# A change to a kernel

A Trainium2 kernel in raw Bass. Each change is traced through the code before it is run; then its result is given, and at the end why.

## The inputs

From the reference program:

~~~python
kernel_name = 'mk_gnn_resnorm_d1_gnn_r32_6c48cc'
~~~

The reference program's inputs, by name, type and shape:

~~~text
x: float32 [3125, 128]
src: int32 [100000]
dst: int32 [100000]
L0_gnn_Wq: float32 [2, 128, 128]
L0_gnn_bq: float32 [2, 128]
L0_gnn_Wk: float32 [2, 128, 128]
L0_gnn_bk: float32 [2, 128]
L0_gnn_Wv: float32 [2, 128, 128]
L0_gnn_bv: float32 [2, 128]
L0_gnn_Wo: float32 [2, 128, 128]
L0_gnn_bo: float32 [2, 128]
L0_gnn_Wpos: float32 [2, 128, 128]
L0_gnn_bpos: float32 [2, 128]
L0_gnn_Wdeg: float32 [2, 1, 128]
L0_gnn_bdeg: float32 [2, 128]
L0_gnn_ln1_g: float32 [2, 128]
L0_gnn_ln1_b: float32 [2, 128]
L0_gnn_ln2_g: float32 [2, 128]
L0_gnn_ln2_b: float32 [2, 128]
L0_gnn_W1: float32 [2, 128, 512]
L0_gnn_b1: float32 [2, 512]
L0_gnn_W2: float32 [2, 512, 128]
L0_gnn_b2: float32 [2, 128]
~~~

## The kernel

This version passes the check below. Parts that the changes do not touch are left out, as marked.

~~~python
import math
import numpy as np
import concourse.bass as bass
from concourse import mybir
from contextlib import ExitStack
F32 = mybir.dt.float32
BF16 = mybir.dt.bfloat16
I32 = mybir.dt.int32
ALU = mybir.AluOpType
ACT = mybir.ActivationFunctionType
AX = mybir.AxisListType
N, E, D, H, L, FF = 3125, 100000, 128, 8, 2, 512
HD = D // H
P = 128
NT = -(-N // P)
NLAST = N - (NT - 1) * P
GC = 8
GE = GC * P
WHOLE = E // GE
SECOND = GE // 2
FIRST = E - WHOLE * GE - SECOND
# ... lines 22 to 29 stand in the diff
FC = FF // P
LO = 64
HI = -(-N // (2 * LO)) * 2
# ... lines 33 to 37 left out
HOTS = 3
# ... lines 39 to 47 left out
FIRST_SLOT, SLOT_END = 18, 42
NSLOT = SLOT_END - FIRST_SLOT
# ... lines 50 to 53 left out
SCALE = float(HD) ** 0.5
# ... lines 55 to 61 left out
assert 2 * SLOT_END % TURN == 0 and 2 * SLOT_END + 10 < NG and 2 * FIRST_SLOT % TURN_OF_DVE == 0 and 2 * SLOT_END % TURN_OF_DVE == 0 and 2 * PAD >= NSLOT and NT % UN == 0 and 0 < FIRST <= SECOND and HB % 2 == 0 and ER < EC and NG % SLOTS == 3
def gnn_program(nc, x_d, src_d, dst_d, W, out_d):
    ctx = ExitStack()
    with ctx:
        def sb(name, shape, dt=F32):
            return ctx.enter_context(nc.sbuf_tensor(name, shape, dt))
        def sem(name):
            return ctx.enter_context(nc.semaphore(name))
        def spread(ap, axis, n):
            new = ap.unsqueeze(axis)
            shape = list(new.shape)
            shape[axis] = n
            return new.broadcast_to(shape)
        def sems(name, n=L):
            return [sem(f"{name}{i}") for i in range(n)]
        x = sb("x", [P, NT, D])
        qkv = sb("qkv", [P, NT, 3 * D])
        q_parts = sb("q_parts", [P, NT, 3 * D], BF16)
# ... lines 80 to 86 stand in the diff
        dist = sb("dist", [P, GE], BF16)
        hotT = sb("hotT", [P, 2, GE], BF16)
        hot = sb("hot", [P, 2, GC, P])
        prod = sb("prod", [P, GE])
        dots = sb("dots", [P, GC * H])
        not_nan = sb("not_nan", [P, GC * H])
        clipped = sb("clipped", [P, GC * H])
        att = sb("att", [P, GC * H])
        msg = sb("msg", [P, 2, GC, MW])
# ... lines 96 to 100 left out
        lane_row = sb("lane_row", [P, P])
        neg_base = sb("neg_base", [P, NT])
        neg_node = sb("neg_node", [P, NT])
# ... lines 104 to 146 left out
        src_i, dst_i, src_f, dst_f, dst_back = row_buf(0, I32), row_buf(1, I32), row_buf(2), row_buf(6), row_buf(7)
# ... lines 148 to 157 left out
        def carve(at, *shape):
            names = " ".join(f"d{k}" for k in range(len(shape)))
            sizes = {f"d{k}": n for k, n in enumerate(shape)}
            return qf[:, at:at + math.prod(shape)].rearrange(f"p ({names}) -> p {names}", **sizes)
# ... lines 162 to 164 left out
        count_bufs = [kv_flat[:, 3 * GE + i * EC:3 * GE + (i + 1) * EC] for i in range(3)]
        lo_i, hi_i = (buf.bitcast(I32) for buf in count_bufs[0:2])
        src_lo = count_bufs[2].bitcast(BF16).rearrange("p (c two) -> p c two", two=2)
        src_hi = hotT[:, :, :].rearrange("p b e -> p (b e)")[:, 0:2 * EC].rearrange("p (c two) -> p c two", two=2)
        src_ci = prod[:, 0:EC].bitcast(I32)
        zT_all = acc[:, :, 0:D]
        self_dots, self_ok, self_clip, self_scores = (
            msg[:, 0, :, :].rearrange("p c n -> p (c n)")[:, k * NT * H:(k + 1) * NT * H] for k in range(4))
        hid_slot = sb("hid_slot", [P, FF])
        ag, agT, x2, x3, z1T, z2, z2T = ([one[:, :]] for one in one_of_each.values())
        z1 = [z[:, 0, :]]
        x2_of = [x2[0], x2_odd[:, :]]
        hid = [hid_slot[:, :]]
# ... lines 178 to 185 stand in the diff
        kv_first = ([ps[:, kv_banks[t // 2], t % 2 * 2 * D:(t % 2 + 1) * 2 * D] for t in range(EARLY_KV)] +
                    [ps[:, kv_banks[(t - EARLY_KV + 4) % 6], 0:2 * D] for t in range(EARLY_KV, NT)])
# ... lines 188 to 199 stand in the diff
        consts = sem("consts")
        src_in = sem("src_in")
        edges_in = sem("edges_in")
# ... lines 203 to 206 left out
        chain = sem("chain")
        src_rows = sem("src_rows")
        rows_T = sem("rows_T")
# ... lines 210 to 216 stand in the diff
        pair_ps = sem("pair_ps")
        tab_ready = sem("tab_ready")
        sq_ready = sem("sq_ready")
        sq_sum = sem("sq_sum")
        deg_sd = sem("deg_sd")
        f_ps = sem("f_ps")
# ... lines 223 to 247 left out
        kv_in = [sems(f"kv_in{l}_", SLOTS) for l in range(L)]
        dist_done = sems("dist_done")
# ... lines 250 to 255 left out
        exp_done = sems("exp_done")
        msg_done = sems("msg_done")
# ... lines 258 to 290 left out
        numbers_read = sem("numbers_read")
        h_part = sems("h_part")
        hid_part = sems("hid_part")
# ... lines 294 to 300 stand in the diff
            read = {}
            def word(d):
                if d not in read:
                    w = eng.value_load(pair_tab[0:1, bass.ds(base + d + 2, 1)], min_val=0, max_val=MAXPAIRS * WORD + WORD - 1)
                    least = 0 if isinstance(base, int) and base + d < 0 else 1
                    read[d] = (eng.snap((w >> WORD_BITS).with_bounds(min_val=least, max_val=MAXPAIRS)),
                               eng.snap((w & (WORD - 1)).with_bounds(min_val=1, max_val=MAXPAIRS + TOFF)))
                return read[d]
# ... lines 309 to 311 left out
        def after(eng, semaphore, n):
            if not isinstance(n, int) or n > 0:
                eng.wait_ge(semaphore, n)
        def chunks_of(g):
            return -(-edges_of(g)[1] // P) if isinstance(g, int) else GC
# ... lines 317 to 322 stand in the diff
            return g // 2 - FIRST_SLOT
        def slot_tile(eng, j):
# ... lines 325 to 329 left out
        def settle(eng):
            eng.wait_ge(consts, NCONST)
# ... lines 332 to 342 left out
        def at(t):
            return bass.ds(t, 1)
# ... lines 345 to 347 left out
        def _(sp):
            sp.dma_start(src_ci[:, 0:ER], src_d[0:P * ER].rearrange("(p c) -> p c", c=ER)).then_inc(src_in, 16)
            sp.wait_ge(pad_clear, 1)
            sp.dma_start(src_ci[0:EREST, ER:ER + 1], src_d[P * ER:E].rearrange("(p c) -> p c", c=1)).then_inc(src_in, 16)
            for rows, d in ((src_i, src_d), (dst_i, dst_d)):
                sp.dma_start(rows[3:NG, :], d[FIRST + SECOND + GE:E].rearrange("(g e) -> g e", e=GE)).then_inc(edges_in, 16)
            sp.wait_ge(rows_clear, 2)
            for rows, d in ((src_i, src_d), (dst_i, dst_d)):
                sp.dma_start(rows[2:3, :], d[FIRST + SECOND:FIRST + SECOND + GE].rearrange("(g e) -> g e", g=1)).then_inc(edges_in, 16)
                sp.dma_start(rows[1:2, 0:SECOND], d[FIRST:FIRST + SECOND].rearrange("(g e) -> g e", g=1)).then_inc(edges_in, 16)
                sp.dma_start(rows[0:1, 0:FIRST], d[0:FIRST].rearrange("(g e) -> g e", g=1)).then_inc(edges_in, 16)
            for l in range(L):
                after(sp, f_done, l)
                def load(to, what, done=raw_in):
                    sp.dma_start(to, what).then_inc(done[l], 16)
# ... lines 363 to 372 left out
            for l in range(L):
                load(wo[:, l, :], W["Wo"][l], kept_in)
# ... lines 375 to 380 stand in the diff
                sp.dma_start(table[:, a:b, :], qkv[:, a:b, D:3 * D]).then_inc(tab_out, 16)
            sp.wait_ge(tab_ready, 1)
            for l in range(L):
                def store(t, s):
                    if l < L - 1:
                        to = kv_tab[l + 1][t * P:(t + 1) * P, :] if isinstance(t, int) else kv_tab[l + 1][bass.ds(t * P, P), :]
                        sp.dma_start(to, qkv[:, at(t), D:3 * D].rearrange("p o d -> p (o d)")).then_inc(row_out[l], 16)
                    else:
                        to = out_d[t * P:(t + 1) * P, :] if isinstance(t, int) else out_tab[bass.ds(t * P, P), :]
                        sp.dma_start(to, z2[s]).then_inc(row_out[l], 16)
                def stored(n):
                    if not isinstance(n, int) or n > 0:
                        wait_for_number(sp, row_out[l], 16 * n)
                def ready(n):
                    wait_for_number(sp, next_done if l < L - 1 else z2_done[l], n)
# ... lines 396 to 406 stand in the diff
                        ready(n + 1)
                        stored(n)
                        store(slot_tile(sp, n), 0)
                start = tail_start(sp)
                with sp.If(start < NT - TAIL):
                    with sp.Fori(start, NT - TAIL) as done:
                        n = early_number(sp, done)
                        ready(n + 1)
                        stored(n)
                        store(early_tile(sp, done), 0)
                n = tail_number(sp)
                stored(n)
                if l == L - 1:
                    sp.dma_start(out_d[P:N, :], out_tab[P:N, :]).then_inc(tab_out, 16)
                ready(n + 1)
                store(0, 0)
                if l == L - 1:
                    stored(n + TAIL)
                    sp.wait_ge(tab_out, 16 * NU + 16)
        @block.gpsimd
        def _(pool):
# ... lines 428 to 430 left out
            pool.memset(ident[:, :], 0.0).then_inc(consts, 1)
            pool.wait_ge(consts, 1)
            pool.affine_select(out=ident[:, :], in_=ident[:, :], compare_op=ALU.not_equal, fill=1.0, base=0,
                               pattern=[[-1, P]], channel_multiplier=1).then_inc(consts, 1)
            pool.memset(ones[:, :], 1.0).then_inc(consts, 1)
            pool.memset(shared[:, :], 1.0 / P).then_inc(consts, 1)
            pool.memset(is_node[:, :], 1.0).then_inc(consts, 1)
            pool.memset(zeros[:, :], 0.0).then_inc(consts, 1)
            pool.wait_ge(consts, 6)
            nc.gpsimd.tensor_tensor(centre[:, :], ident[:, :], shared[:, :], ALU.subtract).then_inc(consts, 1)
            pool.affine_select(out=is_node[:, :], in_=is_node[:, :], compare_op=ALU.is_ge, fill=0.0, base=N - 1,
                               pattern=[[-P, NT]], channel_multiplier=-1).then_inc(consts, 1)
            pool.affine_select(out=opened_before[:, :], in_=ones[0:NG, 0:NG], compare_op=ALU.is_ge, fill=0.0, base=-NG,
                               pattern=[[1, NG]], channel_multiplier=1).then_inc(consts, 1)
            pool.memset(mirror[:, :], 0.0).then_inc(consts, 1)
            pool.wait_ge(consts, 10)
            pool.affine_select(out=mirror[:, :], in_=mirror[:, :], compare_op=ALU.not_equal, fill=1.0, base=1 - NG,
                               pattern=[[1, NG]], channel_multiplier=1).then_inc(consts, 1)
            pool.iota(neg_node[:, :], pattern=[[-P, NT]], base=0, channel_multiplier=-1,
                      allow_small_or_imprecise_dtypes=True).then_inc(consts, 1)
            pool.iota(lane_row[:, :], pattern=[[1, P]], base=0, channel_multiplier=0,
# ... lines 452 to 457 stand in the diff
                    pool.wait_ge(cols_read, 2)
                else:
                    pool.wait_ge(tab_ready, 1)
                    wait_for_number(pool, row_out[l - 1], 16 * (tail_number(pool) + TAIL))
                for g in range(NG):
# ... lines 463 to 465 left out
                    elif l == 0 and g == SLOTS - 1:
                        pool.wait_ge(npair_ready, 1)
                    for c in range(chunks_of(g)):
                        pool.indirect_dma_start(kv[:, u, c, :], None, kv_tab[l][:, :],
                                                bass.IndirectOffsetOnAxis(ap=src_idx[:, c, at(g)], axis=0)).then_inc(kv_in[l][u], 16)
        @block.scalar
        def _(act):
            links = [0]
            def link(ins):
                links[0] += 1
                ins.then_inc(act_chain, 1)
                act.wait_ge(act_chain, links[0])
            def stats_sd():
                act.wait_ge(mv_done, 3)
                nc.scalar.activation(sd[:, :], var[:, :], ACT.Sqrt, bias=eps_col[:, :]).then_inc(sd_done, 1)
            def normalise(t):
                after(act, tp_done, t - UN + 1)
                nc.scalar.activation(z[:, t % UN, :], x[:, t, :], ACT.Identity,
                                     bias=nmr[:, at(t)], scale=rstd[:, at(t)]).then_inc(z_done, 1)
# ... lines 485 to 487 left out
            act.wait_ge(edges_in, 128)
            act.wait_ge(rows_clear, 3)
# ... lines 490 to 495 stand in the diff
            nc.scalar.activation(dst_col[:, :, :].rearrange("p (b c) g -> p b (c g)", b=2), ps[:, 2:4, 0:4 * NG], ACT.Copy).then_inc(cols_read, 1)
            stats_sd()
            def fold_cols(l):
                act.wait_ge(f_ps, 3 * l + 1)
                nc.scalar.activation(posT, ps[:, 5, 0:P], ACT.Copy).then_inc(f_act, 1)
                link(nc.scalar.activation(cvec[:, 0:1], ps[:, 5, P:P + 1], ACT.Identity, bias=vecs[:, l, 4:5]))
                link(nc.scalar.activation(cvec[:, 1:2], cvec[:, 0:1], ACT.Identity, bias=vecs[:, l, 5:6]))
                nc.scalar.activation(c_bc, shared[:, :], ACT.Copy, scale=cvec[:, 1:2])
                nc.scalar.activation(wd_bc, ones[:, :], ACT.Copy, scale=vecs[:, l, 6:7]).then_inc(f_act, 1)
            def fold_scaled(l):
                act.wait_ge(f_ps, 3 * l + 2)
                nc.scalar.activation(w_scaled, ps[:, 6, 0:3 * D], ACT.Copy, scale=vecs[:, l, 0:1]).then_inc(f_act, 1)
            def fold_kept(l):
                act.wait_ge(f_ps, 3 * l + 3)
                nc.scalar.activation(wfold[:, l, :], ps[:, 7, 0:3 * D], ACT.Copy)
                nc.scalar.activation(degw[:, l, :], ps[:, 5, 0:3 * D], ACT.Copy)
                nc.scalar.activation(b1f[:, l, :], ps[:, 6, 0:FC], ACT.Copy)
                nc.scalar.activation(w1g[:, l, :], w1, ACT.Copy, scale=vecs[:, l, 2:3]).then_inc(f_done, 1)
# ... lines 514 to 519 left out
            for t in range(NT):
# ... lines 521 to 523 left out
                nc.scalar.activation(zT_all[:, t, :], tp_first[t % 2], ACT.Copy).then_inc(zT_done, 1)
            act.wait_ge(sq_sum, 1)
            nc.scalar.activation(dcol[:, 1:2], ps[:, 7, 0:1], ACT.Sqrt, scale=1.0 / (N - 1)).then_inc(deg_sd, 1)
            for l in range(L):
                def copy_agT(n, s, banks):
                    act.wait_ge(agT_ps[l], n + 1)
                    nc.scalar.activation(agT[s], banks["agT"], ACT.Copy).then_inc(agT_done[l], 1)
                def inverse_root(n, s, which, moments, log, scale):
# ... lines 532 to 534 left out
                    nc.scalar.activation(spot[:, s, which, 9:10], spot[:, s, which, 8:9], ACT.Exp, scale=-0.5).then_inc(scale, 1)
# ... lines 536 to 539 left out
                def copy_z1T(n, s, banks):
                    act.wait_ge(z1T_ps[l], n + 1)
                    nc.scalar.activation(z1T[s], banks["z1T"], ACT.Copy).then_inc(z1T_done[l], 1)
                def gelu(n, s, banks):
                    act.wait_ge(h_ps[l], n + 1)
                    for c in range(FC):
                        last = nc.scalar.activation(hid[s][:, c * P:(c + 1) * P], banks["h"][c], ACT.Gelu, bias=b1f[:, l, c:c + 1])
                    last.then_inc(h_done[l], 1)
                def copy_z2T(n, s, banks):
                    if l < L - 1:
                        act.wait_ge(z2T_ps, n + 1)
                        nc.scalar.activation(z2T[s], banks["z2T"], ACT.Identity, bias=1.0).then_inc(z2T_done, 1)
# ... lines 552 to 558 left out
                for i in range(NU):
# ... lines 560 to 562 left out
                    nc.scalar.activation(q_parts[:, tb, 0:D], qkv[:, tb, 0:D], ACT.Copy).then_inc(q_part[0], 1)
                for i in range(NU):
                    tb = slice(UN * i, UN * i + UN)
                    act.wait_ge(q_rest, l * NU + i + 1)
                    nc.scalar.activation(q_parts[:, tb, D:2 * D], acc[:, tb, 0:D], ACT.Copy).then_inc(q_part[1], 1)
                    if l == 0 and i < 2:
                        (fold_cols, fold_scaled)[i](1)
                act.sem_inc(hotT_used[l], 2)
# ... lines 571 to 584 stand in the diff
                def weights(u, g):
# ... lines 586 to 602 stand in the diff
                    if even and runs(slot, 2):
                        scale_x3(slot - 2, 0)
                    weights(u, g)
                    if odd and runs(slot, 0):
                        scale_x2(slot, 0)
                    if even and runs(slot, 1):
                        gelu_only()
                        gelu(slot - 1, 0, in_slot)
                    if even and runs(slot, 2):
                        copy_z2T(slot - 2, 0, in_slot)
                    if even and runs(slot, 0):
                        copy_agT(slot, 0, in_slot)
# ... lines 615 to 638 stand in the diff
                        n = early_number(act, done)
                        copy_agT(n, 0, in_slot)
                        scale_x2(n, 0)
# ... lines 642 to 651 left out
                for c in range(FC):
                    act.wait_ge(h_part[l], c + 1)
                    nc.scalar.activation(hid[0][:, c * P:(c + 1) * P], in_tail["h"][c], ACT.Gelu, bias=b1f[:, l, c:c + 1]).then_inc(hid_part[l], 1)
# ... lines 655 to 658 left out
        def _(dve):
            links = [0]
            def link(ins):
                links[0] += 1
                ins.then_inc(chain, 1)
                dve.wait_ge(chain, links[0])
            def tile_stats(t):
                nc.vector.bn_stats(stats[:, at(t), :], x[:, at(t), :]).then_inc(st_done, 1)
            def variance():
# ... lines 668 to 672 left out
                nc.vector.scalar_tensor_tensor(out=gap2[:, :], in0=half_gap[:, :], scalar=0.25, in1=half_gap[:, :],
                                               op0=ALU.mult, op1=ALU.mult).then_inc(mv_done, 1)
# ... lines 675 to 696 left out
            def hot_block(k):
                dve.wait_ge(hot_used, k + 1)
                for hots, parts, n in ((hot_lo, src_lo, LO), (hot_hi, src_hi, HI)):
                    last = nc.vector.tensor_tensor(hots[k % HOTS].rearrange("p c (n two) -> p c n two", two=2),
# ... lines 701 to 715 left out
            def slot_words_out():
# ... lines 717 to 734 left out
                last = slot_row[:, NSLOT:NSLOT + 1]
# ... lines 736 to 789 left out
            dve.wait_ge(tab_ready, 1)
            for l in range(L):
# ... lines 792 to 795 left out
                with blocks() as i:
# ... lines 797 to 800 left out
                    nc.vector.tensor_tensor(prod[:, 0:UN * D].rearrange("p (t d) -> p t d", d=D), qkv[:, tb, 0:D],
                                            qkv[:, tb, D:2 * D], ALU.mult).then_inc(self_prod, 1)
                    dve.wait_ge(q_part[0], l * NU + i + 1)
                    nc.vector.tensor_tensor(rest(tb), qkv[:, tb, 0:D], q_parts[:, tb, 0:D], ALU.subtract).then_inc(q_rest, 1)
                    dve.wait_ge(self_prod, l * NU + i + 1)
                    nc.vector.tensor_reduce(self_dots[:, bass.ds(UN * H * i, UN * H)],
                                            prod[:, 0:UN * D].rearrange("p (n d) -> p n d", d=HD), AX.X, ALU.add).then_inc(self_dot, 1)
                dve.wait_ge(self_dot, l * NU + NU + 1)
                nc.vector.tensor_tensor(self_ok, self_dots, self_dots, ALU.is_equal)
                nc.vector.tensor_scalar(self_clip, self_dots, CLIP * SCALE, -CLIP * SCALE, ALU.min, ALU.max).then_inc(self_mask, 1)
                dve.wait_ge(self_mask, l + 1)
                nc.vector.tensor_tensor(self_scores, self_clip, self_ok, ALU.mult).then_inc(self_att, 1)
                with blocks() as i:
                    tb = bass.ds(UN * i, UN)
                    dve.wait_ge(q_part[1], l * NU + i + 1)
                    nc.vector.tensor_tensor(q_parts[:, tb, 2 * D:3 * D], rest(tb), q_parts[:, tb, D:2 * D], ALU.subtract).then_inc(q_part[2], 1)
                dve.wait_ge(q_part[2], l * NU + NU)
                dve.wait_ge(self_exp, l + 1)
                with blocks() as i:
                    tb = bass.ds(UN * i, UN)
                    nc.vector.tensor_tensor(acc[:, tb, 0:D].rearrange("p t (h d) -> p t h d", d=HD),
                                            qkv[:, tb, 2 * D:3 * D].rearrange("p t (h d) -> p t h d", d=HD),
# ... lines 823 to 829 stand in the diff
                    dve.wait_ge(agg_done[l], end)
                    dve.wait_ge(evac_done[l], end + 1)
                    nc.vector.tensor_tensor(acc[:, at(t), :], acc[:, at(t), :],
                                            agg.unsqueeze(1), ALU.add).then_inc(evac_done[l], 1)
# ... lines 834 to 840 stand in the diff
                        with dve.Fori(a + 1, b) as pr:
                            dve.wait_ge(agg_done[l], pr)
# ... lines 843 to 845 left out
                def share_out(t, n, s):
                    nc.vector.reciprocal(rsum[:, s, :], acc[:, at(t), D:MW].rearrange("p o h -> p (o h)")).then_inc(rs_done[l], 1)
                    dve.wait_ge(rs_done[l], n + 1)
                    nc.vector.tensor_tensor(ag[s].rearrange("p (h d) -> p h d", d=HD),
                                            acc[:, at(t), 0:D].rearrange("p o (h d) -> p (o h) d", d=HD),
                                            spread(rsum[:, s, :], 2, HD), ALU.mult).then_inc(ag_done[l], 1)
# ... lines 852 to 858 left out
                def add_attention(t, n, s, banks, x2s):
                    dve.wait_ge(o_ps[l], n + 1)
                    nc.vector.tensor_tensor(x2s.unsqueeze(1), x_in_l[:, at(t), :], banks["o"].unsqueeze(1), ALU.add).then_inc(x2_sum[l], 1)
                    moments(n, s, 0, x2s, x2_sum[l], x2_stats[l], x2_moments[l])
                def normalise_x2(n, s, x2s):
                    dve.wait_ge(x2_scale[l], n + 1)
                    nc.vector.tensor_scalar(z1[s], x2s, spot[:, s, 0, 6:7], spot[:, s, 0, 9:10],
                                            ALU.subtract, ALU.mult).then_inc(z1_done[l], 1)
                def add_ffn(t, n, s, banks, x2s):
                    dve.wait_ge(y_ps[l], n + 1)
                    if l < L - 1:
                        nc.vector.tensor_tensor(x1[:, at(t), :], x2s.unsqueeze(1), banks["y"].unsqueeze(1), ALU.add).then_inc(x3_sum[l], 1)
                        moments(n, s, 1, x1[:, at(t), :].rearrange("p o d -> p (o d)"), x3_sum[l], x3_stats[l], x3_moments[l])
                    else:
                        nc.vector.tensor_tensor(x3[s], x2s, banks["y"], ALU.add).then_inc(x3_sum[l], 1)
                        dve.wait_ge(x3_sum[l], n + 1)
                        nc.vector.tensor_tensor(x3[s].unsqueeze(1), x3[s].unsqueeze(1), x[:, at(t), :], ALU.add).then_inc(x3_first, 1)
                        moments(n, s, 1, x3[s], x3_first, x3_stats[l], x3_moments[l])
                def normalise_x3(t, n, s, before=None):
# ... lines 878 to 880 left out
                    else:
                        source = x3[s].unsqueeze(1)
                        before = n if before is None else before
# ... lines 884 to 887 left out
                def next_row(t, n, s, banks, before=None):
                    if l < L - 1:
                        dve.wait_ge(next_ps, n + 1)
                        before = n if before is None else before
# ... lines 892 to 895 left out
                def edge_group(u, i, g, word, d, ahead=True, slot=None):
                    half = msg[:, u % 2, :, :]
                    b, shift = word(d)
                    even, odd = (slot is not None and u % 2 == k for k in (0, 1))
                    nch = chunks_of(g)
                    full, scores = nch * P, nch * H
                    a, last_shift = word(d - 1)
                    one_hot(u, g, tile_of(dve, a, shift), hot_done)
                    dve.wait_ge(kv_in[l][u], 16 * (GC * i + nch))
                    dve.wait_ge(hotT_used[l], b + 2)
                    nc.vector.tensor_tensor(prod[:, 0:full].rearrange("p (c d) -> p c d", d=D), kv[:, u, 0:nch, 0:D],
                                            qd[:, 0:full].rearrange("p (c d) -> p c d", d=D), ALU.mult).then_inc(prod_done[l], 1)
# ... lines 908 to 915 left out
                    nc.vector.tensor_reduce(dots[:, 0:scores], prod[:, 0:full].rearrange("p (n d) -> p n d", d=HD), AX.X, ALU.add).then_inc(dot_done[l], 1)
                    dve.wait_ge(dot_done[l], g + 1)
                    nc.vector.tensor_tensor(not_nan[:, 0:scores], dots[:, 0:scores], dots[:, 0:scores], ALU.is_equal).then_inc(hot_more[l], 1)
                    nc.vector.tensor_scalar(clipped[:, 0:scores], dots[:, 0:scores], CLIP * SCALE, -CLIP * SCALE, ALU.min, ALU.max).then_inc(mask_done[l], 1)
                    dve.wait_ge(mask_done[l], g + 1)
                    nc.vector.tensor_tensor(att[:, 0:scores], clipped[:, 0:scores], not_nan[:, 0:scores], ALU.mult).then_inc(att_done[l], 1)
# ... lines 922 to 927 left out
                    opened = isinstance(g, int) and g == 0
# ... lines 929 to 933 left out
                    if ahead:
                        word(d + 1)
# ... lines 936 to 942 stand in the diff
                        evacuate(a, last_shift)
                    if odd and runs(slot, 1):
# ... lines 945 to 948 left out
                for g in range(SLOTS):
                    edge_group(g, 0, g, word, g)
                with dve.Fori(1, 2 * FIRST_SLOT // SLOTS) as i:
                    word = pair_words(dve, SLOTS * i)
                    for u in range(SLOTS):
                        edge_group(u, i, SLOTS * i + u, word, u, ahead=u < SLOTS - 1)
                word = pair_words(dve, 0)
                for g in range(2 * FIRST_SLOT, 2 * FIRST_SLOT + TURN_OF_DVE):
                    edge_group(g % SLOTS, g // SLOTS, g, word, g, slot=slot_at(g))
                with dve.Fori(2 * FIRST_SLOT // TURN_OF_DVE + 1, 2 * SLOT_END // TURN_OF_DVE) as i:
                    word = pair_words(dve, TURN_OF_DVE * i)
                    number = dve.snap((TURN_OF_DVE // 2 * i - FIRST_SLOT).with_bounds(min_val=TURN_OF_DVE // 2, max_val=NSLOT - TURN_OF_DVE // 2))
# ... lines 961 to 1009 left out
        def _(pe):
            MM = nc.tensor.matmul
# ... lines 1012 to 1014 left out
            def count(k):
                pe.wait_ge(hot_ready, k + 1)
                for c in range(0, HB, 2):
                    last = MM(cnt, hot_lo[k % HOTS][:, c:c + 2, :], hot_hi[k % HOTS][:, c:c + 2, :], start=False, stop=True, skip_group_check=True)
                last.then_inc(hot_used, 1)
            def row_transposes():
                pe.wait_ge(src_rows, 2)
                pe.wait_ge(consts, NCONST)
                for which, bank in ((src_f, 0), (dst_f, 2)):
                    for c in range(GC):
                        last = MM(ps[:, bank + c // 4, (c % 4) * NG:(c % 4 + 1) * NG], which[:, c * P:(c + 1) * P], mirror[:, :], start=True, stop=True)
# ... lines 1026 to 1033 left out
            def fold_transpose(l):
# ... lines 1035 to 1037 left out
                for out, what in ((ps[:, 5, 0:P], ident[:, :]), (ps[:, 5, P:P + 1], vecs[:, l, 1:2])):
                    MM(out, wpos, what, start=True, stop=False)
                    last = MM(out, ident[:, :], what, start=False, stop=True)
# ... lines 1041 to 1052 left out
            def fold_hidden(l):
                for c in range(FC):
                    MM(ps[:, 6, c:c + 1], w1[:, c * P:(c + 1) * P], vecs[:, l, 3:4], start=True, stop=False)
                    last = MM(ps[:, 6, c:c + 1], b1_row[:, c * P:(c + 1) * P], ones[0:1, 0:1], start=False, stop=True)
# ... lines 1057 to 1086 left out
            for t in range(NT):
# ... lines 1088 to 1091 left out
                last = MM(q_first[t], zT_all[:, t, :], wfold[:, 0, 0:D], start=True, stop=True)
                if t % 4 == 3 or t == NT - 1:
                    last.then_inc(q_ps, 1)
# ... lines 1095 to 1097 left out
            for l in range(L):
# ... lines 1099 to 1105 left out
                def project_out(n, s, banks):
                    pe.wait_ge(agT_done[l], n + 1)
                    MM(banks["o"], agT[s], wo[:, l, :], start=True, stop=False)
                    MM(banks["o"], ones[0:1, :], bo_row[:, l, :], start=False, stop=True).then_inc(o_ps[l], 1)
# ... lines 1110 to 1112 left out
                def hidden(n, s, banks):
                    pe.wait_ge(z1T_done[l], n + 1)
                    for c in range(FC):
                        last = MM(banks["h"][c], w1g[:, l, c * P:(c + 1) * P], z1T[s], start=True, stop=True)
                    last.then_inc(h_ps[l], 1)
                def project_ffn(n, s, banks):
                    pe.wait_ge(h_done[l], n + 1)
                    for c in range(FC):
                        MM(banks["y"], hid[s][:, c * P:(c + 1) * P], w2[:, l, c, :], start=(c == 0), stop=False)
                    MM(banks["y"], ones[0:1, :], b2_row[:, l, :], start=False, stop=True).then_inc(y_ps[l], 1)
                def transpose_z2(n, s, banks):
                    if l < L - 1:
                        pe.wait_ge(z2_done[l], n + 1)
                        nc.tensor.transpose(banks["z2T"], z2[s], ident[:, :]).then_inc(z2T_ps, 1)
                def project_next(n, s, banks):
# ... lines 1128 to 1133 stand in the diff
                    def gather_pair(pr, first):
                        t = tile_of(pe, pr, shift)
                        pe.wait_ge(hotT_ready[l], pr + 2)
                        for c in range(chunks_of(g)):
                            for k in range(3):
                                last = MM(qd[:, c * P:(c + 1) * P], hotT[:, bass.ds(pr % 2, 1), c * P:(c + 1) * P],
                                          q_parts[:, at(t), k * D:(k + 1) * D], start=first and c % 4 == 0 and k == 0,
                                          stop=True, skip_group_check=True)
                        last.then_inc(hotT_used[l], 1)
# ... lines 1143 to 1146 left out
                def sum_pair(u, g, pr, first=False):
                    if first:
                        pe.wait_ge(hot_done[l], g + 1)
                    else:
                        pe.wait_ge(hot_more[l], pr + (1 if isinstance(g, int) and g == NG - 1 else 2))
                    pe.wait_ge(evac_done[l], pr + 2)
                    nch = chunks_of(g)
                    for c in range(nch):
                        last = MM(agg, hot[:, u % 2, c, :], msg[:, u % 2, c, :], start=(c == 0), stop=(c == nch - 1))
                        if first and c == 0:
                            last.then_inc(sum_begun[l], 1)
                    last.then_inc(agg_done[l], 1)
                def sum_further(u, g, a, b):
                    with pe.If(b > a + 1):
                        with pe.Fori(a + 1, b) as pr:
                            sum_pair(u, g, pr)
                def tail_biases():
# ... lines 1164 to 1173 stand in the diff
                        hidden(slot - 1, 0, in_slot)
                    if even and runs(slot, 2):
                        transpose_z2(slot - 2, 0, in_slot)
                    if even and runs(slot, 0):
                        transpose_ag(slot, 0, in_slot)
                    if not more:
                        tail_biases()
                    if isinstance(g, int) and g >= NG - 3 and more:
                        spare_products(10 if g == NG - 3 else 4, 6)
                    pe.wait_ge(msg_done[l], g + 1)
                    sum_pair(u, g, word(d - 1)[0], first=True)
                    if even and runs(slot, 1):
                        project_ffn(slot - 1, 0, in_slot)
                    if even and runs(slot, 0):
                        project_out(slot, 0, in_slot)
                    if even and runs(slot, 2):
                        project_next(slot - 2, 0, in_slot)
# ... lines 1191 to 1223 stand in the diff
                    with pe.Fori(start, NT - TAIL) as done:
                        n = early_number(pe, done)
                        for part in (transpose_ag, project_out, transpose_z1, hidden, project_ffn, transpose_z2, project_next):
# ... lines 1227 to 1230 left out
                MM(in_tail["o"], agT[0], wo[:, l, :], start=False, stop=True).then_inc(o_ps[l], 1)
# ... lines 1232 to 1235 left out
                for c in range(FC):
                    MM(in_tail["h"][c], w1g[:, l, c * P:(c + 1) * P], z1T[0], start=True, stop=True).then_inc(h_part[l], 1)
                for c in range(FC):
                    pe.wait_ge(hid_part[l], c + 1)
                    last = MM(in_tail["y"], hid[0][:, c * P:(c + 1) * P], w2[:, l, c, :], start=False, stop=(c == FC - 1))
                last.then_inc(y_ps[l], 1)
                if l < L - 1:
                    spare_products(6, 4)
                transpose_z2(n, 0, in_tail)
                if l < L - 1:
                    pe.wait_ge(z2T_done, n + 1)
                    MM(in_tail["kv"], z2T[0], wfold[:, l + 1, D:3 * D], start=True, stop=True).then_inc(tail_ps, 1)
                    MM(in_tail["q"], z2T[0], wfold[:, l + 1, 0:D], start=True, stop=True).then_inc(tail_ps, 1)
_WEIGHTS = ["Wq", "bq", "Wk", "bk", "Wv", "bv", "Wo", "bo", "Wpos", "bpos", "Wdeg", "bdeg",
            "ln1_g", "ln1_b", "ln2_g", "ln2_b", "W1", "b1", "W2", "b2"]
def kernel(**inputs):
# ... lines 1252 to 1257 left out
    def given(name):
        a = _np.ascontiguousarray(inputs[name])
        arrays[f"in_{name}"] = a
        return nc.dram_tensor(f"in_{name}", a.shape, _mybir.dt.from_np(a.dtype), kind="ExternalInput").ap()
# ... lines 1262 to 1267 left out
~~~

## The check

Each version is built for the chip and then run in the instruction-level simulator with its race detector on. The run must end, and the outputs must be finite and agree with the reference within bounds. A version can fail by a data race, a semaphore race, a deadlock, NaN or inf, wrong values, a read of memory that it has not written, or a refusal by the build. The simulator fills memory that was never written with NaN and refuses most reads of bytes that still belong to an earlier tile.

## Change 1, to the kernel above

~~~diff
--- before.py
+++ after.py
@@ -22,8 +22,8 @@
 NG = WHOLE + 2
 MW = D + H
 SLOTS = 4
-ROWS = 3
-TURN = 2 * ROWS
+ROWS = 4
+TURN = 6
 UN = 5
 TURN_OF_DVE = 4
 NU = NT // UN
@@ -80,7 +80,9 @@
         acc = sb("acc", [P, NT, MW])
         x1 = sb("x1", [P, NT, D])
         kv = sb("kv", [P, SLOTS, GC, 2 * D])
-        dst_rows = sb("dst_rows", [P, ROWS, GE], I32)
+        dst_parts = sb("dst_parts", [NG, 2, GE], BF16)
+        part_rows = sb("part_rows", [2, ROWS, GE], BF16)
+        both = sb("both", [2, P], BF16)
         dst_col = sb("dst_col", [P, GC, NG])
         src_idx = sb("src_idx", [P, GC, NG], I32)
         pair_tab = sb("pair_tab", [1, NG + 2], I32)
@@ -178,8 +180,7 @@
         ps = ctx.enter_context(nc.psum_tensor("ps", [P, 8, 512], F32))
         qd = ps[:, 0:2, :].rearrange("p b n -> p (b n)")
         agg = ps[:, 2, 0:MW]
-        lanes = ps[:, 3, 0:P]
-        shares = ps[:, 7, 0:GC * H].rearrange("p (c h) -> p c h", h=H)
+        spread_rows = ps[:, 3:5, :]
         cnt = ps[:, 4, 0:2 * HI]
         tp_first = [ps[:, u, 0:P] for u in range(2)]
         kv_banks = (2, 3, 5, 6, 0, 1)
@@ -188,12 +189,13 @@
         def bank(b, n):
             return ps[:, b, 0:n]
         in_slot = {"agT": bank(5, P), "o": bank(5, P), "z1T": bank(5, P), "h": [ps[:, 6, c * P:(c + 1) * P] for c in range(FC)],
-                   "y": bank(6, P), "z2T": bank(4, P), "qkv": bank(4, 3 * D)}
+                   "y": bank(6, P), "z2T": bank(7, P), "qkv": bank(7, 3 * D)}
         in_tail = {"agT": bank(7, P), "o": bank(1, P), "z1T": bank(7, P), "h": [bank(2 + c, P) for c in range(FC)],
                    "y": bank(0, P), "z2T": bank(7, P), "kv": bank(3, 2 * D), "q": bank(6, D)}
         q_first = [ps[:, t // 4 % 4, t % 4 * D:(t % 4 + 1) * D] for t in range(NT)]
         kv_tab = [nc.dram_tensor(f"kv_tab{l}", [NT * P, 2 * D], F32) for l in range(L)]
         out_tab = nc.dram_tensor("out_tab", [NT * P, D], F32)
+        part_tab = nc.dram_tensor("part_tab", [NG, 2, GE], BF16)
         pad_clear = sem("pad_clear")
         rows_clear = sem("rows_clear")
         refs_done = sem("refs_done")
@@ -210,7 +212,10 @@
         cols_read = sem("cols_read")
         hot_ready = sem("hot_ready")
         hot_used = sem("hot_used")
-        rows_in = [sems(f"rows_in{l}_", ROWS) for l in range(L)]
+        rows_in = sems("rows_in", ROWS)
+        rows_spread = sems("rows_spread")
+        parts_done = sem("parts_done")
+        parts_out = sem("parts_out")
         dst_away = sem("dst_away")
         ext_ready = sem("ext_ready")
         npair_ready = sem("npair_ready")
@@ -294,7 +299,7 @@
         tail_ps = sem("tail_ps")
         tail_q_done = sem("tail_q_done")
         block = ctx.enter_context(nc.Block())
-        NCONST = 14
+        NCONST = 15
         RAW_LOADS = 16
         KEPT_LOADS = 4
         def pair_words(eng, base):
@@ -317,6 +322,8 @@
         def edges_of(g):
             row = NG - 1 - g
             return ((0, FIRST), (FIRST, SECOND))[row] if row < 2 else (FIRST + SECOND + (row - 2) * GE, GE)
+        def rows_of_lane(r):
+            return (NG - 1 - r) // ROWS + 1
         def runs(slot, back):
             return slot is not None and (not isinstance(slot, int) or 0 <= slot - back < NSLOT)
         def slot_at(g):
@@ -375,6 +382,8 @@
                 load(w2[:, l, :, :], W["W2"][l].rearrange("(c p) n -> p c n", p=P), kept_in)
                 load(bo_row[:, l, :], W["bo"][l:l + 1, :], kept_in)
                 load(b2_row[:, l, :], W["b2"][l:l + 1, :], kept_in)
+            sp.wait_ge(parts_done, 2)
+            sp.dma_start(part_tab[:, :, :], dst_parts[:, :, :]).then_inc(parts_out, 16)
             table = kv_tab[0][:, :].rearrange("(t p) d -> p t d", p=P)
             for a, b in zip(TAB_PIECES, TAB_PIECES[1:]):
                 sp.wait_ge(kv_done, b)
@@ -396,11 +405,12 @@
                 for g in range(NG):
                     r = g % ROWS
                     if g >= ROWS:
-                        sp.wait_ge(exp_done[l], max(1, g - ROWS))
+                        sp.wait_ge(rows_spread[l], g - ROWS + 1)
                     elif l:
-                        sp.wait_ge(exp_done[l - 1], NG)
-                    first, n = edges_of(g)
-                    sp.dma_start(dst_rows[:, r, 0:n], dst_d[first:first + n].partition_broadcast(P)).then_inc(rows_in[l][r], 16)
+                        sp.wait_ge(rows_spread[l - 1], NG)
+                    elif g == 0:
+                        sp.wait_ge(parts_out, 16)
+                    sp.dma_start(part_rows[:, r, :], part_tab[NG - 1 - g, :, :]).then_inc(rows_in[r], 16)
                     k, step = divmod(g - 9, 2)
                     if step == 0 and FIRST_SLOT <= k < SLOT_END:
                         n = k - FIRST_SLOT
@@ -452,6 +462,9 @@
                       allow_small_or_imprecise_dtypes=True).then_inc(consts, 1)
             pool.iota(neg_base[:, :], pattern=[[-P, NT]], base=0, channel_multiplier=0,
                       allow_small_or_imprecise_dtypes=True).then_inc(consts, 1)
+            pool.memset(both[:, :], 1.0).then_inc(consts, 1)
+            pool.wait_ge(parts_done, 1)
+            nc.gpsimd.tensor_tensor(dst_parts[:, 1, :], dst_f, dst_parts[:, 0, :], ALU.subtract).then_inc(parts_done, 1)
             for l in range(L):
                 if l == 0:
                     pool.wait_ge(tab_out, 16 * NU)
@@ -490,6 +503,8 @@
             nc.scalar.activation(src_f, src_i, ACT.Copy).then_inc(src_rows, 1)
             nc.scalar.activation(dst_f, dst_i, ACT.Copy).then_inc(src_rows, 1)
             nc.scalar.activation(dst_back, dst_i, ACT.Abs, bias=last_col[0:NG, :]).then_inc(dst_away, 1)
+            act.wait_ge(src_rows, 2)
+            nc.scalar.activation(dst_parts[:, 0, :], dst_f, ACT.Copy).then_inc(parts_done, 1)
             act.wait_ge(rows_T, 1)
             nc.scalar.activation(src_idx[:, :, :].rearrange("p (b c) g -> p b (c g)", b=2), ps[:, 0:2, 0:4 * NG], ACT.Relu).then_inc(cols_read, 1)
             act.wait_ge(rows_T, 2)
@@ -571,14 +586,14 @@
                 act.sem_inc(hotT_ready[l], 1)
                 if l == 0:
                     act.wait_ge(tab_ready, 1)
-                def one_hots(word, d, r, n):
+                def one_hots(word, d, g):
                     a = word(d - 1)[0]
                     b, shift = word(d)
-                    act.wait_ge(rows_in[l][r], 16 * (n + 1))
+                    act.wait_ge(rows_spread[l], g + 1)
                     with act.Fori(a, b) as pr:
                         t = tile_of(act, pr, shift)
                         act.wait_ge(hotT_ready[l], pr + 1)
-                        nc.scalar.activation(dist[:, :], dst_rows[:, r, :], ACT.Abs, bias=neg_node[:, at(t)]).then_inc(dist_done[l], 1)
+                        nc.scalar.activation(dist[:, :].rearrange("p (b e) -> p b e", b=2), spread_rows, ACT.Abs, bias=neg_node[:, at(t)]).then_inc(dist_done[l], 1)
                         act.wait_ge(dist_done[l], pr + 1)
                         act.wait_ge(hotT_used[l], pr + 1)
                         nc.scalar.activation(hotT[:, bass.ds(pr % 2, 1), :], dist[:, :], ACT.Relu, bias=1.0, scale=-1.0).then_inc(hotT_ready[l], 1)
@@ -586,17 +601,16 @@
                     act.wait_ge(att_done[l], g + 1)
                     nch = chunks_of(g)
                     scores = att[:, 0:nch * H].rearrange("p (c h) -> p c h", h=H)
-                    nc.scalar.activation(msg[:, u % 2, 0:nch, D:MW], scores, ACT.Exp, scale=1.0 / SCALE)
-                    nc.scalar.activation(shares[:, 0:nch, :], scores, ACT.Exp, scale=1.0 / SCALE).then_inc(exp_done[l], 1)
+                    nc.scalar.activation(msg[:, u % 2, 0:nch, D:MW], scores, ACT.Exp, scale=1.0 / SCALE).then_inc(exp_done[l], 1)
                 act.wait_ge(self_att, l + 1)
                 nc.scalar.activation(acc[:, :, D:MW], self_scores.rearrange("p (t h) -> p t h", h=H), ACT.Exp,
                                      scale=1.0 / SCALE).then_inc(self_exp, 1)
                 word = pair_words(act, 0)
-                one_hots(word, 0, 0, 0)
+                one_hots(word, 0, 0)
                 if l == 0:
                     fold_kept(1)
-                one_hots(word, 1, 1, 0)
-                def edge_group(word, d, g, u, r, n, slot=None):
+                one_hots(word, 1, 1)
+                def edge_group(word, d, g, u, slot=None):
                     even, odd = (slot is not None and u % 2 == k for k in (0, 1))
                     if even and runs(slot, 1):
                         copy_z1T(slot - 1, 0, in_slot)
@@ -615,24 +629,24 @@
                     if even and runs(slot, 1):
                         log_and_exp()
                     if not isinstance(g, int) or g + 2 < NG:
-                        one_hots(word, d + 2, r, n)
+                        one_hots(word, d + 2, g + 2)
                 for g in range(TURN):
-                    edge_group(word, g, g, g, (g + 2) % ROWS, (g + 2) // ROWS)
+                    edge_group(word, g, g, g)
                 with act.Fori(1, 2 * FIRST_SLOT // TURN) as i:
                     word = pair_words(act, TURN * i)
                     for u in range(TURN):
-                        edge_group(word, u, TURN * i + u, u, (u + 2) % ROWS, TURN // ROWS * i + (u + 2) // ROWS)
+                        edge_group(word, u, TURN * i + u, u)
                 word = pair_words(act, 0)
                 for g in range(2 * FIRST_SLOT, 2 * FIRST_SLOT + TURN):
-                    edge_group(word, g, g, g, (g + 2) % ROWS, (g + 2) // ROWS, slot=slot_at(g))
+                    edge_group(word, g, g, g, slot=slot_at(g))
                 with act.Fori(2 * FIRST_SLOT // TURN + 1, 2 * SLOT_END // TURN) as i:
                     word = pair_words(act, TURN * i)
                     number = act.snap((TURN // 2 * i - FIRST_SLOT).with_bounds(min_val=TURN // 2, max_val=NSLOT - TURN // 2))
                     for u in range(TURN):
-                        edge_group(word, u, TURN * i + u, u, (u + 2) % ROWS, TURN // ROWS * i + (u + 2) // ROWS, slot=number + u // 2)
+                        edge_group(word, u, TURN * i + u, u, slot=number + u // 2)
                 word = pair_words(act, 0)
                 for g in range(2 * SLOT_END, NG):
-                    edge_group(word, g, g, g, (g + 2) % ROWS, (g + 2) // ROWS, slot=slot_at(g))
+                    edge_group(word, g, g, g, slot=slot_at(g))
                 start = tail_start(act)
                 with act.If(start < NT - TAIL):
                     with act.Fori(start, NT - TAIL) as done:
@@ -823,7 +837,6 @@
                                             spread(acc[:, tb, D:MW], 3, HD), ALU.mult).then_inc(self_msg, 1)
                 dve.wait_ge(self_msg, l * NU + NU)
                 dve.wait_ge(f_done, L)
-                link(nc.vector.tensor_copy(lanes, lane_row[:, :]))
                 dve.sem_inc(evac_done[l], 2)
                 def evacuate(end, shift):
                     t = tile_of(dve, end - 1, shift)
@@ -834,7 +847,7 @@
                 def one_hot(u, g, t, done):
                     nch = chunks_of(g)
                     nc.vector.scalar_tensor_tensor(out=hot[:, u % 2, 0:nch, :], in0=dst_col[:, 0:nch, at(g)].broadcast_to([P, nch, P]),
-                                                   scalar=neg_base[:, at(t)], in1=spread(lanes, 1, nch),
+                                                   scalar=neg_base[:, at(t)], in1=spread(lane_row[:, :], 1, nch),
                                                    op0=ALU.add, op1=ALU.is_equal).then_inc(done[l], 1)
                 def further_tiles(u, g, a, b, shift):
                     with dve.If(b > a + 1):
@@ -936,7 +949,7 @@
                     dve.wait_ge(exp_done[l], g + 1)
                     nc.vector.tensor_tensor(half[:, 0:nch, 0:D].rearrange("p c (h d) -> p c h d", d=HD),
                                             kv[:, u, 0:nch, D:2 * D].rearrange("p c (h d) -> p c h d", d=HD),
-                                            spread(shares[:, 0:nch, :], 3, HD), ALU.mult).then_inc(msg_done[l], 1)
+                                            spread(half[:, 0:nch, D:MW], 3, HD), ALU.mult).then_inc(msg_done[l], 1)
                     if even and runs(slot, 0):
                         dve.wait_ge(ag_done[l], slot + 1)
                     if not opened:
@@ -1128,6 +1141,14 @@
                     if l < L - 1:
                         pe.wait_ge(z2T_done, n + 1)
                         MM(banks["qkv"], z2T[s], wfold[:, l + 1, :], start=True, stop=True).then_inc(next_ps, 1)
+                def spread_row(u, g, n, before):
+                    r = u % ROWS
+                    pe.wait_ge(rows_in[r], 16 * (l * rows_of_lane(r) + n + 1))
+                    if not (isinstance(g, int) and g == 0):
+                        pe.wait_ge(dist_done[l], before)
+                    for h in range(2):
+                        last = MM(spread_rows[:, h, :], both[:, :], part_rows[:, r, h * (GE // 2):(h + 1) * (GE // 2)], start=True, stop=True)
+                    last.then_inc(rows_spread[l], 1)
                 def gather_q(u, g, a, b, shift):
                     if not (isinstance(g, int) and g == 0):
                         pe.wait_ge(prod_done[l], g)
@@ -1164,10 +1185,12 @@
                     pe.wait_ge(prod_done[l], NG)
                     MM(in_tail["o"], ones[0:1, :], bo_row[:, l, :], start=True, stop=False)
                     MM(in_tail["y"], ones[0:1, :], b2_row[:, l, :], start=True, stop=False)
-                def pe_group(u, g, word, d, more=True, slot=None):
+                def pe_group(u, g, i, word, d, more=2, slot=None):
                     even, odd = (slot is not None and u % 2 == k for k in (0, 1))
                     if more:
                         gather_q(u + 1, g + 1, word(d)[0], *word(d + 1))
+                    if more > 1:
+                        spread_row(u + 2, g + 2, i + (u + 2) // ROWS, word(d + 1)[0])
                     if not (isinstance(g, int) and g == 0):
                         sum_further(u + 1, g - 1, word(d - 2)[0], word(d - 1)[0])
                     if even and runs(slot, 1):
@@ -1191,33 +1214,39 @@
                     if odd and runs(slot, 0):
                         transpose_z1(slot, 0, in_slot)
                 word = pair_words(pe, 0)
+                if l == 0:
+                    pe.wait_ge(tab_ready, 1)
+                    spread_row(0, 0, 0, 0)
                 pe.wait_ge(q_part[2], l * NU + NU)
+                if l:
+                    spread_row(0, 0, 0, 0)
                 gather_q(0, 0, word(-1)[0], *word(0))
+                spread_row(1, 1, 0, word(0)[0])
                 for g in range(SLOTS):
-                    pe_group(g, g, word, g)
+                    pe_group(g, g, 0, word, g)
                 pe.wait_ge(f_done, L)
                 with pe.Fori(1, 2 * FIRST_SLOT // SLOTS) as i:
                     word = pair_words(pe, SLOTS * i)
                     for u in range(SLOTS):
-                        pe_group(u, SLOTS * i + u, word, u)
+                        pe_group(u, SLOTS * i + u, i, word, u)
                 word = pair_words(pe, 0)
                 for g in range(2 * FIRST_SLOT, 2 * FIRST_SLOT + SLOTS):
-                    pe_group(g % SLOTS, g, word, g, slot=slot_at(g))
+                    pe_group(g % SLOTS, g, g // SLOTS, word, g, slot=slot_at(g))
                 with pe.Fori(2 * FIRST_SLOT // SLOTS + 1, 2 * SLOT_END // SLOTS) as i:
                     word = pair_words(pe, SLOTS * i)
                     number = pe.snap((SLOTS // 2 * i - FIRST_SLOT).with_bounds(min_val=SLOTS // 2, max_val=NSLOT - SLOTS // 2))
                     for u in range(SLOTS):
-                        pe_group(u, SLOTS * i + u, word, u, slot=number + u // 2)
+                        pe_group(u, SLOTS * i + u, i, word, u, slot=number + u // 2)
                 word = pair_words(pe, 0)
                 for g in range(2 * SLOT_END, 2 * SLOT_END + SLOTS):
-                    pe_group(g % SLOTS, g, word, g, slot=slot_at(g))
+                    pe_group(g % SLOTS, g, g // SLOTS, word, g, slot=slot_at(g))
                 with pe.Fori(2 * SLOT_END // SLOTS + 1, NG // SLOTS) as i:
                     word = pair_words(pe, SLOTS * i)
                     for u in range(SLOTS):
-                        pe_group(u, SLOTS * i + u, word, u)
+                        pe_group(u, SLOTS * i + u, i, word, u)
                 word = pair_words(pe, 0)
                 for g in range(NG // SLOTS * SLOTS, NG):
-                    pe_group(g % SLOTS, g, word, g, more=g < NG - 1)
+                    pe_group(g % SLOTS, g, g // SLOTS, word, g, more=NG - 1 - g)
                 sum_further(NG - 1, NG - 1, word(NG - 2)[0], word(NG - 1)[0])
                 start = tail_start(pe)
                 with pe.If(start < NT - TAIL):
~~~

### Trace

1. Hunks, in order.
- Constants: `ROWS` 3 to 4, `TURN` kept at 6 as a literal.
- SBUF: `dst_rows` goes; `dst_parts`, `part_rows` and `both` come.
- PSUM: `lanes` (bank 3) and `shares` (bank 7) go; `spread_rows` takes banks 3 and 4; slot `z2T` and `qkv` move from bank 4 to bank 7.
- DRAM `part_tab`; semaphores `rows_in` (one set for both layers), `rows_spread`, `parts_done`, `parts_out`; `NCONST` 15; `rows_of_lane`.
- SP: stores `part_tab`, then loads two-partition rows.
- Pool: memset of `both`, subtract into `dst_parts[:, 1]`.
- ACT: `dst_parts[:, 0]`; `one_hots` reads PSUM; one exp instead of two.
- DVE: no `lanes` copy; `one_hot` reads `lane_row`; the message product reads `half[..., D:MW]`.
- PE: `spread_row`, and new arguments to `pe_group`.

2. Constants. N=3125 gives NT=25; E=100000 gives WHOLE=97, SECOND=512, FIRST=160, NG=99. The assert's 84 % 6 is 0 and 99 % 4 is 3. Per partition, 12288 B leave and 4096+8192+256=12544 B arrive, a growth of 256 B. The whole total cannot be formed from the printed lines.

3. Does `NCONST = 15` match the increments? ident 1, 2; ones 3; shared 4; is_node 5; zeros 6; centre 7; is_node 8; opened_before 9; mirror 10, 11; neg_node 12; lane_row 13; neg_base 14; both 15. The match is exact. The memset of `both` precedes Pool's new wait, so engines waiting for 15 are not held by it.

4. Values. Indices reach 3124, where bf16 spacing is 16. The first part rounds and the remainder is a small integer, exact in bf16. `both` is ones, K=2, and the fp32 PSUM sum restores the index exactly. `Abs` with `neg_node` then gives 0 or at least 1, and the bf16 `dist` preserves that distinction. In group 98 only 160 of 1024 elements are real; the rest come from `dst_f`, which ACT writes in full from `dst_i` after `rows_clear`. Masking of padded edges still rests on `dst_col`.

5. Order of the parts. ACT waits `src_rows` 2, writes part 0, increments `parts_done`; Pool waits 1, subtracts, increments; SP waits 2 and stores; the first row load waits `parts_out` 16. Could a gather overwrite `dst_f` while Pool reads it? Lines placing `row_buf` are unseen. Pool's layer-0 gathers wait `tab_out` 16*NU, and SP issues those table DMAs only after `sp.wait_ge(parts_done, 2)`. That line covers the gathers. SP's wait comes after the layer-1 weight loads, which need `f_done` 1; the ACT part copy stands earlier in ACT's stream, so no cycle forms.

6. Lane counts. `rows_of_lane` gives (98-r)//4+1 = 25, 25, 25, 24, total 99. `spread_row(0,0,0,0)` waits 16. From g=3, u+2=5, lane 1 and n=0+1: wait 32, for group 5. At g=96, u=0, i=24: group 98, lane 2, n=24, wait 400. Layer 1, group 0 waits 16*26=416. `more` is 2, 1, 0 at g=96, 97, 98, so group 98 is the last spread. Counts agree.

7. Can two loads share a lane's semaphore in flight? Load g waits `rows_spread` g-3, so spread g-4 has completed, and that spread waited for its load's full increment. Layer 1's first loads wait `rows_spread[0]` 99. The increment sits on the second matmul; the Trainium skill's tensor-engine page says matmuls complete in program order, so it covers the first half as well.

8. PSUM reuse by ACT. ACT reads banks 3 and 4 after `rows_spread` g+1. PE's next spread waits `dist_done` at `before`: word(0)[0] for group 1, word(d+1)[0] for g+2, exactly all pairs through the preceding group. Several tiles per group therefore read the banks before they change.

9. Deadlock? ACT one_hots(0) needs spread 0, issued before gather 0. One_hots(1) needs spread 1, issued after gather 0, whose hotT ACT has already produced. Later, spread g+2 follows gather g+1, which already needs all of group g+1's distances; ACT asks for spread g+2 only at the end of group g. SP's store at g=2k+9 waits for slot k, whose last matmul is in group 2k+4, while row 2k+10 is needed in pe_group(2k+8). No cycle appears.

10. DVE. `lane_row` is its own SBUF tensor, and two start-0 SBUF inputs are legal. The removed `link` keeps its own count, so later waits stay consistent. The work before `evac_done` is held by `self_msg`. For the message product, `exp_done` g+1 orders ACT's write before the read. Could ACT's write two groups later meet that read? DVE's evacuation of group g requires `agg_done`, hence PE past `msg_done` of g, and precedes `att_done` of g+2, for which ACT waits. The write cannot come early.

11. Bank 7. `fold_kept(1)` reads it, but PE waits `f_done` L before the slots. With `shares` gone, no other printed slot use remains. In the tail, `agT` also uses bank 7, after an early tile's `qkv` read. `transpose_ag` is fed by DVE's `share_out`; VectorE is FIFO, so a share after the previous `next_row` protects it. DVE's tail lines are unseen.

12. First spread in layer 0, ahead of `q_part[2]`. Bank 3 earlier held `kv_first` and `q_first` (t=12 to 15), bank 4 held `cnt`. The only new wait is `tab_ready` 1. The evacuating and incrementing lines are left out, so whether it follows the bank-3 evacuation is not printed. Layer 1 needs more, since the tail writes kv to bank 3; there the spread stands after `q_part[2]`, which follows DVE's reads of the new K values.

13. Weighing. No printed line yields a certain fault: values, counts and waits agree. The forecast is a pass.

Verdict before the run: it passes the check (chance of passing: 70 in 100).

### Result

The version passed the check. It also gave the right result on a Trainium2 chip.

## Why change 1 passed

A near version failed with a data race:

~~~text
PsumBankConflict: PSUM bank conflict (core 0): PE WRITE(ps) and the earlier Activation READ(ps) both use PSUM bank 7, partitions 0-31, and nothing orders them: the earlier instruction is Activation instruction #92 and engine PE is only synchronized with Activation instructions through #91.
Prior Instruction I-6965 : ACT Activation wait:S[f_ps]>=6 out=[dt.float32@wfold_set+384:[[768, 128], [1, 384]]] in=[dt.float32@ps_set+3584:[[4096, 128], [1, 384]], 0, 1, 0] func=ActivationFunctionType.Copy 
[cut]
~~~

From that version to this one:

~~~diff
--- before.py
+++ after.py
@@ -181,5 +181,5 @@
         qd = ps[:, 0:2, :].rearrange("p b n -> p (b n)")
         agg = ps[:, 2, 0:MW]
-        spread_rows = ps[:, 3:8:4, :]
+        spread_rows = ps[:, 3:5, :]
         cnt = ps[:, 4, 0:2 * HI]
         tp_first = [ps[:, u, 0:P] for u in range(2)]
@@ -190,5 +190,5 @@
             return ps[:, b, 0:n]
         in_slot = {"agT": bank(5, P), "o": bank(5, P), "z1T": bank(5, P), "h": [ps[:, 6, c * P:(c + 1) * P] for c in range(FC)],
-                   "y": bank(6, P), "z2T": bank(4, P), "qkv": bank(4, 3 * D)}
+                   "y": bank(6, P), "z2T": bank(7, P), "qkv": bank(7, 3 * D)}
         in_tail = {"agT": bank(7, P), "o": bank(1, P), "z1T": bank(7, P), "h": [bank(2 + c, P) for c in range(FC)],
                    "y": bank(0, P), "z2T": bank(7, P), "kv": bank(3, 2 * D), "q": bank(6, D)}
~~~

The weak place is PE's new early write of `spread_rows`. `fold_kept(1)` on ACT stands right after `one_hots(word, 0, 0)` and copies bank 7 into `wfold`, then banks 5 and 6, and increments `f_done` on its last instruction. PE issues `spread_row(1, 1, 0, word(0)[0])` before `pe.wait_ge(f_done, L)`. Its waits, `rows_in` and `dist_done`, reach ACT only as far as group 0's distances, and gather 0 only as far as group 0's one-hots.

The near version had `spread_rows = ps[:, 3:8:4, :]`, banks 3 and 7. Its message names ACT #92, the `wfold` copy out of bank 7 in `fold_kept`, with PE synchronized only through #91. The PE writer's id is cut; it is likely the second half of `spread_row` for group 1.

`spread_rows = ps[:, 3:5, :]` removes that write from bank 7. Slot `z2T` and `qkv` move from bank 4 to bank 7 in exchange, and all slot work stands after `pe.wait_ge(f_done, L)`. The rule comes from the message and the skill's PSUM page: two engines on one bank and partition quadrant need an ordering.

The trace in hindsight. The forecast was right. Step 11 decided it: bank 7 is read by `fold_kept(1)`, and PE waits `f_done` before the slots. It did not say that the spreads of groups 0 and 1 run ahead of that wait, so only the choice of banks 3 and 4 keeps them clear.

Step 12, "The only new wait is `tab_ready` 1", is false: `spread_row` also waits `rows_in[0]` for 16 there; SP issues that load after its own `tab_ready` wait.

The lane counts 25, 25, 25, 24 and waits 32, 400 and 416 recount correctly, as do 12288 B, 12544 B and the 15 constants.

Steps 5, 11 (tail) and 12 rested partly on left-out lines; the pass settles the open bank 3 and tail bank 7 doubts for the simulator only on the paths that the run took, and the chip run gave right results.

To carry over. When PSUM banks are reassigned for a matmul that runs early, list every engine still reading each bank, and check that the matmul stands behind a wait that covers that read, such as one on its increment or on that of a later compute instruction of the same engine, not merely behind an earlier increment of the same engine.
